# A change to a kernel

A Trainium2 kernel in Tile for eight cores. Each change is traced through the code before it is run; then its result is given, and at the end why.

## The inputs

From the reference program:

~~~python
kernel_name = 'mk_macaron_d1_jaxref_r4_05bff1'
~~~

The reference program's inputs, by name, type and shape, before any split over the cores:

~~~text
L0_attn_x: bfloat16 [2, 2048, 256]
L0_attn_Wp: bfloat16 [256, 40]
L0_attn_bp: bfloat16 [40]
L0_attn_Wv: bfloat16 [256, 256]
L0_attn_Wo: bfloat16 [256, 256]
L0_ffn_attn_nw: bfloat16 [256]
L0_ffn_attn_nb: bfloat16 [256]
L0_ffn_wg: bfloat16 [256, 8]
L0_ffn_inter_w: bfloat16 [8, 256, 1024]
L0_ffn_inter_b: bfloat16 [8, 1024]
L0_ffn_output_w: bfloat16 [8, 1024, 256]
L0_ffn_output_b: bfloat16 [8, 256]
L0_ffn_res_inter_w: bfloat16 [256, 1024]
L0_ffn_res_inter_b: bfloat16 [1024]
L0_ffn_res_output_w: bfloat16 [1024, 256]
L0_ffn_res_output_b: bfloat16 [256]
L0_ffn_res_coef: bfloat16 [256, 2]
~~~

## The kernel

This version passes the check below. Parts that the changes do not touch are left out, as marked.

~~~python
import concourse.bass as bass
import concourse.tile as tile
from concourse import mybir
F32 = mybir.dt.float32
F16 = mybir.dt.float16
BF16 = mybir.dt.bfloat16
I32 = mybir.dt.int32
U32 = mybir.dt.uint32
ALU = mybir.AluOpType
ACT = mybir.ActivationFunctionType
AX = mybir.AxisListType
GROUPS = [list(range(8))]
CORES = ("core_a", "core_b", "hbm")
def input_shard_spec():
    return {
        "L0_attn_x": ("core_a", ("core_b", "hbm"), None),
        "L0_ffn_inter_w": (CORES, None, None),
        "L0_ffn_inter_b": (CORES, None),
        "L0_ffn_output_w": (CORES, None, None),
        "L0_ffn_output_b": (CORES, None),
    }
class Kernel:
    def __init__(self, tc, ins, outs):
        self.tc, self.nc, self.ins, self.out = tc, tc.nc, ins, outs[0]
    def constants(self, cp):
        nc, ins = self.nc, self.ins
        pid = nc.partition_id()
        xv = ins["L0_attn_x"][0, :, :].rearrange("(i p) c -> p i c", p=128)
        self.xbf = cp.tile([128, 4, 256], BF16, name="xbf")
        self.wgc = cp.tile([128, 2, 10], BF16, name="wgc_bf")
        self.colb = cp.tile([128, 20], BF16, name="colb")
        def column(lo, n, name, eng):
            src = ins[name][:] if len(ins[name].shape) == 1 else ins[name][0, :]
            eng.dma_start(out=self.colb[:, lo:lo + n], in_=src.rearrange("(k p) -> p k", p=128))
        nc.sync.dma_start(out=self.xbf[:, 0:2, :], in_=xv[:, 0:2, :])
        nc.scalar.dma_start(out=self.xbf[:, 2:4, :], in_=xv[:, 2:4, :])
        column(0, 2, "L0_ffn_attn_nw", nc.sync)
        nc.scalar.dma_start(out=self.wgc[:, :, 0:8], in_=ins["L0_ffn_wg"].rearrange("(k p) e -> p k e", p=128))
        column(2, 2, "L0_ffn_attn_nb", nc.sync)
        nc.scalar.dma_start(out=self.wgc[:, :, 8:10], in_=ins["L0_ffn_res_coef"].rearrange("(k p) e -> p k e", p=128))
        late_loads = []
        def load(name, shape, src, late=False):
            t = cp.tile(shape, BF16, name=name)
            if late:
                late_loads.append((t, src))
            else:
                nc.sync.dma_start(out=t[:], in_=src)
            return t
        def load_late(lo, hi):
            for t, src in late_loads[lo:hi]:
                first = t[0:1, 0:1] if len(t.shape) == 2 else t[0:1, 0, 0:1]
                nc.gpsimd.memset(first, 0.0)
                nc.sync.dma_start(out=t[:], in_=src)
        self.load_late = load_late
        column(12, 8, "L0_ffn_res_inter_b", nc.sync)
        self.rw1 = load("rw1", [128, 2, 1024], ins["L0_ffn_res_inter_w"].rearrange("(k p) n -> p k n", p=128))
        column(4, 8, "L0_ffn_inter_b", nc.sync)
        self.ew1 = load("ew1", [128, 2, 1024], ins["L0_ffn_inter_w"].rearrange("o (k p) n -> p (o k) n", p=128), late=True)
        self.ew2 = load("ew2", [128, 8, 256], ins["L0_ffn_output_w"].rearrange("o (k p) n -> p (o k) n", p=128), late=True)
        self.eb2 = load("eb2", [128, 256], ins["L0_ffn_output_b"][0, :].partition_broadcast(128), late=True)
        self.wv = load("wv", [128, 2, 256], ins["L0_attn_Wv"].rearrange("(k p) n -> p k n", p=128), late=True)
        self.wp = load("wp", [128, 2, 40], ins["L0_attn_Wp"].rearrange("(k p) n -> p k n", p=128), late=True)
        self.bp = load("bp", [128, 40], ins["L0_attn_bp"][:].partition_broadcast(128), late=True)
        self.rw2 = load("rw2", [128, 8, 256], ins["L0_ffn_res_output_w"].rearrange("(k p) n -> p k n", p=128), late=True)
        self.rb2 = load("rb2", [128, 256], ins["L0_ffn_res_output_b"][:].partition_broadcast(128), late=True)
        self.wo = load("wo", [128, 2, 256], ins["L0_attn_Wo"].rearrange("(k p) n -> p k n", p=128), late=True)
        ones = cp.tile([128, 128], F32, name="ones")
        nc.gpsimd.memset(ones[:], 1.0)
        def tile(name, shape, dt=F32, fill=None):
            t = cp.tile(shape, dt, name=name)
            if fill is not None:
                nc.gpsimd.memset(t[:], fill)
            return t
        def select(name, dt, op):
            t = tile(name, [128, 128], dt)
            nc.gpsimd.affine_select(out=t[:], in_=ones[:], compare_op=op, fill=0.0, base=0, pattern=[[1, 128]], channel_multiplier=-1)
            return t
        def ramp(ap, step, n, base=0, mult=0):
            nc.gpsimd.iota(ap, pattern=[[step, n]], base=base, channel_multiplier=mult, allow_small_or_imprecise_dtypes=True)
        self.fill = cp.tile([128, 512], BF16, name="fill")
        nc.vector.memset(self.fill[:], 0.5)
        self.idb = select("idb", BF16, ALU.is_equal)
        self.half = tile("half", [128, 4], fill=-0.5)
        self.epsr = tile("epsr", [128, 2], fill=1e-5)
        nc.gpsimd.memset(self.epsr[:, 1:2], 1e-17)
        self.onesb = tile("onesb", [1, 128], BF16, fill=1.0)
        self.ones256b = tile("ones256b", [128, 128], BF16, fill=1.0 / 256.0)
        ones256 = tile("ones256", [128, 128], fill=1.0 / 256.0)
        self.rev8 = tile("rev8", [128, 8])
        ramp(self.rev8[:], -1, 8, base=8)
        self.id16 = select("id16", F16, ALU.is_equal)
        self.id32 = select("id32", F32, ALU.is_equal)
        self.zero = tile("zero", [32, 128], fill=0.0)
        self.io16 = tile("io16", [32, 512], F16)
        ramp(self.io16[:], 1, 512)
        self.g1 = tile("g1", [64, 512], F16)
        self.g3 = tile("g3", [32, 512], F16)
        self.row = tile("row", [64, 130], F16)
        self.nrow = tile("nrow", [32, 130], F16)
        self.cols = tile("cols", [128, 20])
        self.myrev = tile("myrev", [128, 1])
        self.bw = tile("bw", [128, 10])
        self.gh = tile("gh", [128, 2, 10], F16)
        self.gl = tile("gl", [128, 2, 10], F16)
        gw = tile("gw", [128, 2, 10])
        w32 = tile("w32", [128, 2, 10])
        bcol = tile("bcol", [128, 2, 128])
        self.mpre = tile("mpre", [32, 4, 128], F16)
        self.wcol = tile("wcol", [128, 1])
        io32 = tile("io32", [32, 32])
        jcol = tile("jcol", [32, 1])
        wf = tile("wf", [128, 4, 32], F16)
        def setup_gate(ps):
            def scaled(k):
                nc.vector.tensor_scalar(out=gw[:, k, :], in0=w32[:, k, :], scalar1=self.cols[:, k:k + 1], scalar2=None, op0=ALU.mult)
            def shifts(k):
                nc.vector.tensor_copy(bcol[:, k, :], self.cols[:, 2 + k:3 + k].to_broadcast([128, 128]))
            def step0():
                nc.vector.tensor_copy(self.cols[:, 0:4], self.colb[:, 0:4])
                nc.vector.tensor_copy(w32[:], self.wgc[:])
            def step1():
                scaled(0)
                scaled(1)
                self.pm = ps.tile([128, 10], F32, name="pm", tag="sm")
                for k in range(2):
                    nc.tensor.matmul(self.pm[:], lhsT=ones256[:], rhs=gw[:, k, :], start=k == 0, stop=k == 1)
            def step2():
                shifts(0)
                shifts(1)
                self.pmb = ps.tile([128, 10], F32, name="pmb", tag="po", bufs=2)
                for k in range(2):
                    nc.tensor.matmul(self.pmb[:], lhsT=bcol[:, k, :], rhs=w32[:, k, :], start=k == 0, stop=k == 1)
                self.spin(5)
            def step3():
                nc.vector.tensor_tensor(out=gw[:], in0=gw[:], in1=self.pm[:].unsqueeze(1).to_broadcast([128, 2, 10]), op=ALU.subtract)
                nc.vector.tensor_copy(self.gh[:], gw[:])
                nc.vector.tensor_tensor(out=self.gl[:], in0=gw[:], in1=self.gh[:], op=ALU.subtract)
            def step4():
                nc.vector.tensor_copy(self.bw[:], self.pmb[:])
            return step0, step1, step2, step3, step4
        self.setup_gate = setup_gate
        def constants_late():
            self.upper = select("upper", F32, ALU.is_gt)
            self.upperi = select("upperi", F32, ALU.is_ge)
            nc.gpsimd.memset(self.row[32:33, :], 0.0)
            nc.gpsimd.memset(self.row[32:33, 128:129], 1.0)
            ramp(self.row[0:32, 129:130], 0, 1, mult=128)
            ramp(self.nrow[:, 129:130], 0, 1, mult=-128)
            ramp(self.g1[32:33, :], 1, 512)
            ramp(io32[:], 1, 32)
            ramp(jcol[:], 0, 1, mult=1)
            self.ones16 = tile("ones16", [128, 1], F16, fill=1.0)
            self.upper16 = select("upper16", F16, ALU.is_gt)
        self.constants_late = constants_late
        def constants_attention():
            self.causal = select("causal", F16, ALU.is_ge)
            for d in range(5):
                nc.gpsimd.memset(wf[:, :, (1 << d):(2 << d)], sum(2.0 ** -k for k in range(d + 1, 6)) / 5.0)
            nc.gpsimd.memset(wf[:, :, 0:1], 0.0)
            nc.gpsimd.memset(self.snd[:, :, :, 32:33], 1.0)
            nc.gpsimd.memset(self.kf[:, :, 0:1], 1.0)
            nc.gpsimd.memset(self.kt[:], 0.0)
            nc.gpsimd.memset(self.qt[:], 0.0)
        self.constants_attention = constants_attention
        def setup_routing():
            nc.vector.tensor_copy(self.cols[:, 4:20], self.colb[:, 4:20])
            nc.vector.tensor_copy(self.myrev[:], self.rev8[:, bass.ds(pid, 1)])
        self.setup_routing = setup_routing
        def setup_blocks():
            mp4 = tile("mp4", [32, 4])
            nc.vector.tensor_scalar(out=mp4[:], in0=io32[:, bass.ds(pid * 4, 4)], scalar1=jcol[:], scalar2=None, op0=ALU.is_gt)
            nc.vector.tensor_copy(self.mpre[:], mp4[:].unsqueeze(2).to_broadcast([32, 4, 128]))
        self.setup_blocks = setup_blocks
        def setup_wcol(ps):
            pw = ps.tile([128, 128], F16, name="pw", tag="sm")
            nc.tensor.transpose(pw[:], wf[:].rearrange("p a f -> p (a f)"), self.id16[:])
            nc.vector.tensor_copy(self.wcol[:], pw[:, 0:1])
        self.setup_wcol = setup_wcol
    def stat_tiles(self, sp):
        self.st = sp.tile([128, 4, 6], F32, name="st")
        self.mv = sp.tile([128, 4, 2], F32, name="mv")
        self.sq = sp.tile([128, 2, 4], F32, name="sq")
        self.rs = sp.tile([128, 2, 4], F32, name="rs")
        self.nms = sp.tile([128, 4], F32, name="nms")
        self.dum = sp.tile([128, 2], F32, name="dum")
    def bn(self, xt, i):
        self.nc.vector.bn_stats(out=self.st[:, i, :], in_=xt[:, i, :])
    def ag(self, i):
        self.nc.vector.bn_aggr(out=self.mv[:, i, :], in_=self.st[:, i, :])
    def eps(self, lo, hi, e):
        nc = self.nc
        nc.vector.tensor_scalar(out=self.sq[:, e, lo:hi], in0=self.mv[:, lo:hi, 1], scalar1=self.epsr[:, e:e + 1], scalar2=None, op0=ALU.add)
    def pow(self, lo, hi, e):
        self.nc.gpsimd.tensor_tensor(out=self.rs[:, e, lo:hi], in0=self.sq[:, e, lo:hi], in1=self.half[:, lo:hi], op=ALU.pow)
    def neg_mean(self, lo, hi, e):
        self.nc.vector.scalar_tensor_tensor(out=self.nms[:, lo:hi], in0=self.mv[:, lo:hi, 0], scalar=-1.0, in1=self.rs[:, e, lo:hi],
                                            op0=ALU.mult, op1=ALU.mult)
    def spin(self, n, cols=512):
        spun = self.pool.tile([128, 512], F32, name="spun", tag="ph", bufs=3)
        for _ in range(n):
            self.nc.tensor.matmul(spun[:, 0:cols], lhsT=self.fill[:, 0:128], rhs=self.fill[:, 0:cols], start=True, stop=True)
    def load_table(self, func):
        self.nc.scalar.activation(out=self.dum[:, 1:2], in_=self.dum[:, 0:1], func=func)
    def normed(self, z16, xt, i, e):
        self.nc.scalar.activation(out=z16[:, i, :], in_=xt[:, i, :], func=ACT.Identity, scale=self.rs[:, e, i:i + 1], bias=self.nms[:, i:i + 1])
    def send_z(self, cc, n, z16, i):
        zv = self.zall[n][:, :].rearrange("(r i p) c -> i p r c", i=4, p=128)
        return cc.remote_dma_broadcast_einops(zv[i], z16[:, i, :], remote_sem=self.sems[3 * n], repeat="R p c -> S p R c", exact_deps=True)
    def front(self, sp, pp, cc, xt):
        nc = self.nc
        z16 = sp.tile([128, 4, 256], F16, name="z16")
        xp = pp.tile([128, 2, 512], BF16, name="xp", tag="tr", bufs=2)
# ... lines 213 to 217 left out
        xs = sp.tile([128, 2, 512], BF16, name="xs")
# ... lines 219 to 236 left out
        self.normed(z16, xt, 0, 1)
        self.inc_z = self.send_z(cc, 0, z16, 0)
        bn(xt, 3)
        gate[2]()
# ... lines 241 to 245 left out
        pw(3)
        self.inc_z += self.send_z(cc, 0, z16, 1)
        nm(2)
        self.normed(z16, xt, 2, 1)
# ... lines 250 to 254 left out
        lg = pp.tile([128, 4, 10], F32, name="lg", tag="sm")
# ... lines 256 to 260 left out
    def ffn(self, sp, pp, cc, n, xt, z16, lg, finish):
        nc, tc = self.nc, self.tc
        s_z, s_v, s_y = self.sems[3 * n:3 * n + 3]
        zall, yall, vall = self.zall[n], self.yall[n], self.vall[n]
        mv, rs, nms, cols = self.mv, self.rs, self.nms, self.cols
        lgs = sp.tile([128, 4, 10], F32, name="lgs")
        rs_all = rs[:, 1, :].unsqueeze(2).to_broadcast([128, 4, 10])
        if n == 0:
            nc.vector.tensor_tensor(out=lgs[:], in0=lg[:], in1=rs_all, op=ALU.mult)
        else:
            nc.vector.tensor_tensor(out=lgs[:], in0=lg[:], in1=self.lx[:], op=ALU.add)
            nc.vector.tensor_tensor(out=lgs[:], in0=lgs[:], in1=rs_all, op=ALU.mult)
        nc.vector.tensor_tensor(out=lgs[:], in0=lgs[:], in1=self.bw[:].unsqueeze(1).to_broadcast([128, 4, 10]), op=ALU.add)
        mx = sp.tile([128, 4, 2], F32, name="mx")
        nc.vector.tensor_reduce(out=mx[:, :, 0], in_=lgs[:, :, 0:8], axis=AX.X, op=ALU.max)
        oh = sp.tile([128, 4, 8], F32, name="oh")
# ... lines 277 to 280 left out
        vme = sp.tile([128, 4], F32, name="vme")
        nc.vector.tensor_reduce(out=vme[:], in_=oh[:], axis=AX.X, op=ALU.max)
        inc_v = cc.remote_dma_broadcast_einops(vall[:], vme[:], remote_sem=s_v, repeat="R p f -> S p R f")
        for i in (2, 3):
            self.inc_z += self.send_z(cc, n, z16, i)
        if n == 0:
            self.load_late(0, 3)
        cc.wait_inc(s_v, inc_v, acquire=[vall[:]])
        zt = pp.tile([128, 2, 512], F16, name="zt", tag="tr", bufs=2)
        for i in range(4):
# ... lines 291 to 294 left out
        at16 = sp.tile([128, 2, 512], F16, name="at16")
        def affine(dst, src, k, eng):
            if eng is nc.scalar:
                nc.scalar.activation(out=dst, in_=src, func=ACT.Identity, scale=cols[:, k:k + 1], bias=cols[:, 2 + k:3 + k])
            else:
                nc.vector.tensor_scalar(out=dst, in0=src, scalar1=cols[:, k:k + 1], scalar2=cols[:, 2 + k:3 + k], op0=ALU.mult, op1=ALU.add)
        self.spin(4)
        affine(at16[:, 0, :], zt[:, 0, :], 0, nc.scalar)
# ... lines 303 to 305 left out
        hr = sp.tile([128, 8, 512], F16, name="hid")
        def res1(m):
            ph = pp.tile([128, 512], F32, name="ph", bufs=3)
            for k in range(2):
                nc.tensor.matmul(ph[:], lhsT=self.rw1[:, k, m * 128:(m + 1) * 128], rhs=at16[:, k, :], start=k == 0, stop=k == 1)
            nc.scalar.activation(out=hr[:, m, :], in_=ph[:], func=ACT.Gelu_apprx_tanh, bias=cols[:, 12 + m:13 + m])
        pos = []
        def res2(h):
            pos.append(pp.tile([128, 2, 256], F32, name="pr", tag="tr", bufs=2))
            for u in range(2):
                for k in range(8):
                    i = 2 * h + u
                    nc.tensor.matmul(pos[h][:, u, :], lhsT=hr[:, k, i * 128:(i + 1) * 128], rhs=self.rw2[:, k, :], start=k == 0, stop=k == 7)
        res1(0)
        vflat = vall[:].rearrange("p r i -> p (r i)")
        vt = pp.tile([32, 128], F32, name="vt", tag="sm")
        nc.tensor.transpose(vt[:], vflat, self.id32[:])
        mt = sp.tile([32, 128], F32, name="mt")
        nc.vector.tensor_scalar(out=mt[:], in0=vt[:], scalar1=self.myrev[0:32, :], scalar2=None, op0=ALU.is_equal)
        cum = sp.tile([32, 128], F32, name="cum")
        nc.vector.tensor_tensor_scan(out=cum[:], data0=mt[:], data1=self.zero[:], initial=0.0, op0=ALU.add, op1=ALU.add)
        res1(1)
        pb = pp.tile([32, 2], F32, name="pb", tag="sm")
# ... lines 329 to 332 left out
        row, nrow, g1, g3 = self.row, self.nrow, self.g1, self.g3
        nc.gpsimd.tensor_scalar(out=nrow[:, 0:128], in0=cum[:], scalar1=-1.0, scalar2=0.0, op0=ALU.mult, op1=ALU.add)
        nc.vector.tensor_copy(row[0:32, 0:128], cum[:])
        nc.vector.tensor_scalar(out=g1[0:32, :], in0=self.io16[:], scalar1=pb[:, 0:1], scalar2=None, op0=ALU.is_ge)
# ... lines 337 to 339 left out
        ct = sp.tile([128, 4], F32, name="ct")
        tok = sp.tile([128, 4], U32, name="tok")
        junk = sp.tile([128, 128], F16, name="junk")
        xe = sp.tile([128, 4, 256], F16, name="xe")
        sels = []
        for h in range(2):
            sel = pp.tile([128, 2, 256], F32, name="sel", tag="tr", bufs=2)
# ... lines 347 to 351 left out
        for h, sel in enumerate(sels):
            for u in range(2):
                c = 2 * h + u
                nc.vector.tensor_scalar(out=junk[:], in0=sel[:, u, 0:128], scalar1=sel[:, u, 128:129], scalar2=None,
                                        op0=ALU.is_le, op1=ALU.add, accum_out=ct[:, c:c + 1])
                nc.vector.tensor_tensor(out=tok[:, c:c + 1], in0=sel[:, u, 129:130], in1=ct[:, c:c + 1], op=ALU.add)
        cc.wait_inc(s_z, self.inc_z, acquire=[zall[:, :]])
        for c in range(4):
            nc.gpsimd.indirect_dma_start(out=xe[:, c, :], out_offset=None, in_=zall[:, :],
# ... lines 361 to 363 left out
        oha = sp.tile([128, 8, 32], F16, name="oha")
        nc.vector.tensor_tensor(out=oha[:], in0=vflat.unsqueeze(1).to_broadcast([128, 8, 32]),
                                in1=self.rev8[:].unsqueeze(2).to_broadcast([128, 8, 32]), op=ALU.is_equal)
        oho = sp.tile([128, 4, 8], F16, name="oho")
# ... lines 368 to 376 left out
        pc = pp.tile([32, 8], F32, name="pc", tag="sm")
        for e in range(8):
            nc.tensor.matmul(pc[:, e:e + 1], lhsT=oha[:, e, :], rhs=self.ones16[:], start=True, stop=True)
        cnt = sp.tile([32, 8], F16, name="cnt")
        nc.vector.tensor_copy(cnt[:], pc[:])
        ae = sp.tile([128, 2, 512], F16, name="ae")
        he = sp.tile([128, 8, 512], F16, name="hide")
        ye = sp.tile([128, 4, 256], F16, name="ye")
        def load_half(h):
            xt_ = pp.tile([128, 2, 256], F16, name="xet", tag="tr", bufs=2)
            for u in range(2):
                for k in range(2):
                    nc.tensor.transpose(xt_[:, k, u * 128:(u + 1) * 128], xe[:, 2 * h + u, k * 128:(k + 1) * 128], self.id16[:])
            sl_ = slice(h * 256, (h + 1) * 256)
            for k in range(2):
                affine(ae[:, k, sl_], xt_[:, k, :], k, nc.vector)
        def first(h, m):
            ph = pp.tile([128, 256], F32, name="pf", tag="ph", bufs=3)
            for k in range(2):
                nc.tensor.matmul(ph[:], lhsT=self.ew1[:, k, m * 128:(m + 1) * 128], rhs=ae[:, k, h * 256:(h + 1) * 256],
                                 start=k == 0, stop=k == 1)
            nc.scalar.activation(out=he[:, m, h * 256:(h + 1) * 256], in_=ph[:], func=ACT.Gelu_apprx_tanh, bias=cols[:, 4 + m:5 + m])
        yv = yall[:, :].rearrange("(r i p) c -> i p r c", i=4, p=128)
        inc_y = 0
        def send_y(po, c):
            nc.vector.tensor_tensor(out=ye[:, c, :], in0=po[:, c % 2, :], in1=self.eb2[:], op=ALU.add)
            return cc.remote_dma_broadcast_einops(yv[c], ye[:, c, :], remote_sem=s_y, repeat="R p c -> S p R c", exact_deps=True)
        pse = {}
        def seconds(h, k):
            if k == 0:
                pse[h] = pp.tile([128, 2, 256], F32, name="po", bufs=2)
            for u in range(2):
                c = 2 * h + u
                nc.tensor.matmul(pse[h][:, u, :], lhsT=he[:, k, c * 128:(c + 1) * 128], rhs=self.ew2[:, k, :],
                                 start=k == 0 and u == 0, stop=k == 7, skip_group_check=True)
# ... lines 412 to 416 left out
        pl = pp.tile([128, 4, 8], F32, name="pl", tag="sm")
# ... lines 418 to 420 left out
        lsel = sp.tile([128, 4, 8], F32, name="lsel")
        nc.vector.tensor_tensor(out=lsel[:], in0=pl[:], in1=oho[:], op=ALU.mult)
        loc = sp.tile([128, 4], F32, name="loc")
        nc.vector.tensor_reduce(out=loc[:], in_=lsel[:], axis=AX.X, op=ALU.add)
        sl = sp.tile([128, 4], F32, name="sl")
        nc.vector.tensor_scalar(out=sl[:], in0=vme[:], scalar1=-512.0, scalar2=4096.0, op0=ALU.mult, op1=ALU.add)
        slot = sp.tile([128, 4], U32, name="slot")
        nc.vector.scalar_tensor_tensor(out=slot[:], in0=loc[:], scalar=511.0, in1=sl[:], op0=ALU.min, op1=ALU.add)
        nc.vector.tensor_reduce(out=mx[:, :, 1], in_=lgs[:, :, 8:10], axis=AX.X, op=ALU.max)
        es = sp.tile([128, 4, 10], F32, name="es")
        nc.vector.tensor_tensor(out=es[:, :, 0:8], in0=lgs[:, :, 0:8], in1=mx8, op=ALU.subtract)
        nc.vector.tensor_tensor(out=es[:, :, 8:10], in0=lgs[:, :, 8:10], in1=mx[:, :, 1:2].to_broadcast([128, 4, 2]), op=ALU.subtract)
        bsc = sp.tile([128, 4, 2], F32, name="bsc")
        nc.vector.tensor_scalar(out=bsc[:, :, 0], in0=rs[:, 0, :], scalar1=0.5, scalar2=1.0, op0=ALU.mult, op1=ALU.add)
        nc.vector.scalar_tensor_tensor(out=bsc[:, :, 1], in0=mv[:, :, 0], scalar=-0.5, in1=rs[:, 0, :], op0=ALU.mult, op1=ALU.mult)
        base = sp.tile([128, 4, 256], F32, name="base")
        for i in range(4):
            nc.gpsimd.tensor_scalar(out=base[:, i, :], in0=xt[:, i, :], scalar1=bsc[:, i, 0:1], scalar2=bsc[:, i, 1:2], op0=ALU.mult, op1=ALU.add)
        for m in range(2, 18):
            if m < 16:
# ... lines 441 to 448 left out
        sm = sp.tile([128, 4, 2], F32, name="sms")
        nc.vector.tensor_reduce(out=sm[:, :, 0], in_=es[:, :, 0:8], axis=AX.X, op=ALU.add)
        nc.vector.tensor_reduce(out=sm[:, :, 1], in_=es[:, :, 8:10], axis=AX.X, op=ALU.add)
        nc.vector.reciprocal(sm[:], sm[:])
        hc0 = sp.tile([128, 4], F32, name="hc0")
        wm = sp.tile([128, 4], F32, name="wm")
        nc.vector.scalar_tensor_tensor(out=hc0[:], in0=es[:, :, 8], scalar=0.5, in1=sm[:, :, 1], op0=ALU.mult, op1=ALU.mult)
        nc.vector.scalar_tensor_tensor(out=wm[:], in0=es[:, :, 9], scalar=0.5, in1=sm[:, :, 1], op0=ALU.mult, op1=ALU.mult)
        nc.vector.tensor_tensor(out=wm[:], in0=wm[:], in1=sm[:, :, 0], op=ALU.mult)
        nc.vector.scalar_tensor_tensor(out=wm[:], in0=loc[:], scalar=512.0, in1=wm[:], op0=ALU.is_lt, op1=ALU.mult)
        for i in range(4):
            nc.vector.scalar_tensor_tensor(out=base[:, i, :], in0=self.rb2[:], scalar=hc0[:, i:i + 1], in1=base[:, i, :],
                                           op0=ALU.mult, op1=ALU.add)
        res2(0)
        if n == 0:
# ... lines 464 to 466 left out
        if n == 0:
            self.spin(10)
        cc.wait_inc(s_y, inc_y, acquire=[yall[:, :]])
        me = sp.tile([128, 4, 256], F16, name="me")
        for i in range(4):
            nc.gpsimd.indirect_dma_start(out=me[:, i, :], out_offset=None, in_=yall[:, :],
                                         in_offset=bass.IndirectOffsetOnAxis(ap=slot[:, i:i + 1], axis=0))
        for i in range(4):
            nc.vector.scalar_tensor_tensor(out=base[:, i, :], in0=pos[i // 2][:, i % 2, :], scalar=hc0[:, i:i + 1], in1=base[:, i, :],
                                           op0=ALU.mult, op1=ALU.add)
        finish(me, wm, base)
    def setup_lead(self, sp, pp):
        nc = self.nc
        pm = pp.tile([128, 512], F32, name="pm2", tag="ph", bufs=3)
        self.wvc = sp.tile([128, 2, 256], F16, name="wvc")
        self.wpc = sp.tile([128, 2, 40], F16, name="wpc")
        for w, o, wc, n in ((self.wp, 256, self.wpc, 40), (self.wv, 0, self.wvc, 256)):
            for k in range(2):
                nc.tensor.matmul(pm[:, o:o + n], lhsT=self.ones256b[:], rhs=w[:, k, :], start=k == 0, stop=k == 1)
        pms = sp.tile([128, 296], F32, name="pms")
        nc.scalar.activation(out=pms[:], in_=pm[:, 0:296], func=ACT.Copy)
        for w, o, wc, n in ((self.wp, 256, self.wpc, 40), (self.wv, 0, self.wvc, 256)):
            nc.gpsimd.tensor_tensor(out=wc[:], in0=w[:], in1=pms[:, o:o + n].unsqueeze(1).to_broadcast([128, 2, n]), op=ALU.subtract)
    def lead_turn(self, sp, pp, i):
        nc = self.nc
        ht = pp.tile([128, 2, 128], F16, name="ht", tag="tr", bufs=2)
        for k in range(2):
            nc.tensor.transpose(ht[:, k, :], self.h16[:, i, k * 128:(k + 1) * 128], self.id16[:])
        hts = sp.tile([128, 2, 128], F16, name="hts", bufs=4)
        nc.scalar.activation(out=hts[:], in_=ht[:], func=ACT.Copy)
        return hts
    def lead_product(self, pp, hts):
        nc = self.nc
        pv = pp.tile([128, 512], F32, name="pv", tag="ph", bufs=3)
        for k in range(2):
            nc.tensor.matmul(pv[:, 256:296], lhsT=hts[:, k, :], rhs=self.wpc[:, k, :], start=k == 0, stop=k == 1)
        for k in range(2):
            nc.tensor.matmul(pv[:, 0:256], lhsT=hts[:, k, :], rhs=self.wvc[:, k, :], start=k == 0, stop=k == 1)
        return pv
    def lead_values(self, pv, i, eng):
        nc, rs = self.nc, self.rs[:, 0, i:i + 1]
        out, src = self.snd[:, :, i, 0:32], pv[:, 0:256].rearrange("p (h d) -> p h d", h=8)
        if eng is nc.scalar:
            nc.scalar.activation(out=out, in_=src, func=ACT.Copy, scale=rs)
        else:
            nc.vector.tensor_scalar(out=out, in0=src, scalar1=rs, scalar2=None, op0=ALU.mult)
    def lead_paths(self, sp, pv, i):
        nc = self.nc
        lin = sp.tile([128, 40], F32, name="lin", bufs=2)
        nc.vector.scalar_tensor_tensor(out=lin[:], in0=pv[:, 256:296], scalar=self.rs[:, 0, i:i + 1], in1=self.bp[:], op0=ALU.mult, op1=ALU.add)
        nc.scalar.activation(out=self.snd[:, :, i, 33:38], in_=lin[:].rearrange("p (h d) -> p h d", h=8), func=ACT.Tanh, scale=0.5)
    def exchange_heads(self, cc):
        snd = self.snd
        s = self.sems[6]
        inc = cc.remote_dma_broadcast_einops(self.rcv[:].rearrange("p (r i) f -> p r (i f)", r=8), snd[:].rearrange("p s i f -> p s (i f)"),
                                             remote_sem=s, rearrange="R P S F -> S P R F")
        cc.wait_inc(s, inc, acquire=[self.rcv[:]])
    def attend(self, sp, pp, ppool):
        nc, kf, kt, qt, rcv, cs = self.nc, self.kf, self.kt, self.qt, self.rcv, self.cs
        offs = [0, 512, 1024, 896]
        def features(eng, b):
            t = slice(16 * b, 16 * b + 16)
            for d in range(5):
                w = 1 << d
                eng.tensor_tensor(out=kf[:, t, w:2 * w], in0=kf[:, t, 0:w],
                                        in1=rcv[:, t, 33 + d:34 + d].to_broadcast([128, 16, w]), op=ALU.mult)
        def flip(t0, n, pk):
            for x in range(n):
                nc.tensor.transpose(pk[0:32, x, :], kf[:, t0 + x, :], self.id16[:])
        def take(t0, n, pk, x=0):
            nc.vector.tensor_copy(qt[0:32, t0:t0 + n, :], pk[0:32, x:x + n, :])
        def keys(t0, n, eng):
            eng.tensor_scalar(out=kt[0:32, t0:t0 + n, :], in0=qt[0:32, t0:t0 + n, :], scalar1=self.wcol[0:32, :], scalar2=0.0, op0=ALU.mult, op1=ALU.add)
        def bounded(step):
            if step == 0:
                self.okc = sp.tile([128, 2], F32, name="okc")
                nc.vector.tensor_reduce(out=self.okc[:, 0:1], in_=rcv[:, :, 33:38], axis=AX.XY, op=ALU.max, apply_absolute_value=True)
                self.okh = sp.tile([128, 1], F16, name="okh")
                nc.vector.tensor_scalar(out=self.okh[:], in0=self.okc[:, 0:1], scalar1=1.0, scalar2=None, op0=ALU.is_le)
                t = pp.tile([1, 1], F32, name="tp")
                nc.tensor.matmul(t[:], lhsT=self.okh[:], rhs=self.ones16[:], start=True, stop=True)
                self.okn = sp.tile([1, 1], I32, name="okn")
                nc.vector.tensor_copy(self.okn[:], t[:])
            else:
                self.bounded = nc.values_load(self.okn[:], engines=self.branching, min_val=0, max_val=128)
        chunks = []
# ... lines 553 to 555 left out
        avs = pp.tile([128, 2, 4, 64], F32, name="av", bufs=1)
        def score(n):
# ... lines 558 to 561 left out
            def mm(dst, j, lo):
                nc.tensor.matmul(dst, lhsT=kt[:, j, :], rhs=qall[:, lo:512], start=True, stop=True)
            s = psum[n] = pp.tile([128, 2, 512], F32, name="s", bufs=3)
# ... lines 565 to 568 left out
            elif c == "b":
                mm(s[:, 0, 0:256], q0 + 2, 256)
            else:
                for u in range(2):
                    mm(s[:, u, :], 16 * b + c + u, 0)
        def exponent(n):
            nb, c = chunks[n]
            if nb not in state:
                state[nb] = (ppool.tile([128, 12, 512], F16, name="full"), ppool.tile([128, 1280], F16, name="diag"))
# ... lines 578 to 583 left out
            elif c == "b":
                nc.scalar.activation(out=diag[:, 1024:1280], in_=s[:, 0, 0:256], func=ACT.Exp)
                nc.vector.tensor_tensor(out=diag[:, 1024:1152], in0=diag[:, 1024:1152], in1=self.causal[:], op=ALU.mult)
            else:
                nc.scalar.activation(out=full[:, c:c + 2, :], in_=s[:], func=ACT.Exp)
        def values(n):
# ... lines 590 to 595 left out
            if c == "a" or c == "b":
                for t in ((0, 1, 3) if c == "a" else (2,)):
                    for i in range(t, 4):
                        o = offs[t] + (i - t) * 128
                        todo.append((i, diag[:, o:o + 128], 4 * Q + t))
            else:
                todo = [(i, full[:, c + u, i * 128:(i + 1) * 128], c + u) for u in range(2) for i in range(4)]
            av = avs[:, nb % 2]
# ... lines 604 to 606 left out
            if final:
                q0 = 16 * b + 4 * Q
                rc = ppool.tile([128, 4, 1], F32, name="rc")
                nc.vector.reciprocal(rc[:], av[:, :, 32:33])
                nc.vector.tensor_tensor(out=cs[:, q0:q0 + 4, :], in0=av[:, :, 0:32], in1=rc[:].to_broadcast([128, 4, 32]), op=ALU.mult)
        def x_logits(step):
            if step < 4:
                part = (self.h16, self.l16)[step // 2]
                t = pp.tile([128, 2, 256], F16, name="tp")
                for u in range(2):
                    i = 2 * (step % 2) + u
                    for k in range(2):
                        nc.tensor.transpose(t[:, k, u * 128:(u + 1) * 128], part[:, i, k * 128:(k + 1) * 128], self.id16[:])
                if step % 2 == 0:
                    self.xs2[step // 2] = sp.tile([128, 2, 512], F16, name="xs2%d" % (step // 2))
                lo = 256 * (step % 2)
                nc.vector.tensor_copy(self.xs2[step // 2][:, :, lo:lo + 256], t[:])
            elif step == 4:
                t = pp.tile([128, 4, 10], F32, name="tp")
# ... lines 626 to 632 left out
            elif step == 5:
                t = pp.tile([128, 2, 256], BF16, name="tp")
# ... lines 635 to 637 left out
                self.wot = sp.tile([128, 2, 256], BF16, name="wot")
                nc.vector.tensor_copy(self.wot[:], t[:])
            else:
                t = pp.tile([128, 2, 10], F32, name="tp")
# ... lines 642 to 649 left out
        pka = pp.tile([128, 4, 512], F16, name="pka", tag="s", bufs=3)
        pkb = pp.tile([128, 16, 128], F16, name="pkb", tag="s", bufs=3)
# ... lines 652 to 659 left out
        pk = pp.tile([128, 8, 128], F16, name="tp")
# ... lines 661 to 666 left out
        def later(x):
            tiles[x] = pp.tile([128, 8, 128], F16, name="tp")
            flip(16 + 4 * x, 4, tiles[x])
            take(16 + 4 * x, 4, tiles[x])
            keys(16 + 4 * x, 4, nc.gpsimd)
        for x in range(4):
            steps[3 + 2 * x] = lambda x=x: later(x)
        for x in range(7):
            steps[11 + x] = lambda x=x: x_logits(x)
        N = len(chunks)
        steps[18] = lambda: bounded(0)
        steps[20] = lambda: bounded(1)
        for n in range(N):
            exponent(n)
            if n in (0, 1):
                steps[n]()
            if n + 2 < N:
                score(n + 2)
            if n > 0:
                values(n - 1)
            if n > 1 and n in steps:
                steps[n]()
        values(N - 1)
    def attend_shifted(self, sp, pp):
        nc, tc, kt, qt, rcv, cs = self.nc, self.tc, self.kt, self.qt, self.rcv, self.cs
        at = sp.tile([128, 2048], F32, name="at")
        nc.gpsimd.iota(at[:], pattern=[[1, 2048]], base=0, channel_multiplier=0, allow_small_or_imprecise_dtypes=True)
        last = sp.tile([128, 16], F32, name="last")
        nc.gpsimd.iota(last[:], pattern=[[128, 16]], base=0, channel_multiplier=1, allow_small_or_imprecise_dtypes=True)
        low = sp.tile([128, 2048], F32, name="low")
        top = sp.tile([128, 2], F32, name="top")
        row = sp.tile([128, 16, 128], F16, name="prow")
        turned = sp.tile([128, 16, 128], F16, name="pturn")
        with tc.For_i(0, 2) as b:
            with tc.For_i(0, 16) as j:
                nc.vector.tensor_scalar(out=low[:], in0=at[:], scalar1=last[:, bass.ds(j, 1)], scalar2=-3e38, op0=ALU.is_gt, op1=ALU.mult)
                for h in range(2):
                    s = pp.tile([128, 2, 512], F32, name="s", bufs=3)
                    for x in range(2):
                        nc.tensor.matmul(s[:, x, :], lhsT=qt[:, bass.ds(b * 16 + j, 1), :].rearrange("f o t -> f (o t)"),
                                         rhs=kt[:, bass.ds(b * 16 + (8 * h + 4 * x), 4), :].rearrange("f o t -> f (o t)"), start=True, stop=True)
                    part = low[:, h * 1024:(h + 1) * 1024]
                    nc.vector.tensor_tensor(out=part, in0=s[:].rearrange("p a k -> p (a k)"), in1=part, op=ALU.add)
                nc.vector.tensor_reduce(out=top[:, 0:1], in_=low[:], axis=AX.X, op=ALU.max)
                nc.vector.tensor_scalar(out=top[:, 1:2], in0=top[:, 0:1], scalar1=-1.0, scalar2=None, op0=ALU.mult)
                nc.scalar.activation(out=row[:].rearrange("p a k -> p (a k)"), in_=low[:], func=ACT.Exp, bias=top[:, 1:2])
                t = pp.tile([128, 16, 128], F16, name="s", bufs=3)
                for x in range(16):
                    nc.tensor.transpose(t[:, x, :], row[:, x, :], self.id16[:])
                nc.vector.tensor_copy(turned[:], t[:])
                av = pp.tile([128, 2, 4, 64], F32, name="av", bufs=1)
                for x in range(16):
                    nc.tensor.matmul(av[:, 0, 0, 0:33], lhsT=turned[:, x, :], rhs=rcv[:, bass.ds(b * 16 + x, 1), 0:33].rearrange("p o f -> p (o f)"),
                                     start=x == 0, stop=x == 15)
                nc.vector.reciprocal(top[:, 1:2], av[:, 0, 0, 32:33])
                nc.vector.tensor_scalar(out=cs[:, bass.ds(b * 16 + j, 1), :].rearrange("p o f -> p (o f)"), in0=av[:, 0, 0, 0:32], scalar1=top[:, 1:2],
                                        scalar2=None, op0=ALU.mult)
    def merge(self, sp, pp, cc, xt, xo):
        nc = self.nc
        s = self.sems[7]
        inc = cc.remote_dma_broadcast_einops(self.cr[:].rearrange("p r i d -> p r (i d)"), self.cs[:].rearrange("p (s i) d -> p s (i d)", s=8),
                                             remote_sem=s, rearrange="R P S F -> S P R F")
        cc.wait_inc(s, inc, acquire=[self.cr[:]])
        z16 = sp.tile([128, 4, 256], F16, name="z16")
        lg = pp.tile([128, 4, 10], F32, name="lg", tag="sm")
        ctss = []
        self.spin(5)
        cta = sp.tile([128, 4, 2, 4, 32], F16, name="cta")
        for i in range(4):
            nc.vector.tensor_copy(cta[:, i], self.cr[:, :, i, :].rearrange("p (k r) d -> p k r d", k=2))
        def turn(i):
            pt = pp.tile([128, 2, 128], F16, name="pt", tag="tr", bufs=2)
            for k in range(2):
                nc.tensor.transpose(pt[:, k, :], cta[:, i, k, :, :].rearrange("p r d -> p (r d)"), self.id16[:])
            cts = sp.tile([128, 2, 128], F16, name="cts", bufs=4)
            nc.scalar.activation(out=cts[:], in_=pt[:], func=ACT.Copy)
            ctss.append(cts)
        def project(i):
            cts = ctss[i]
            po = pp.tile([128, 256], F32, name="pq", tag="po", bufs=2)
            for k in range(2):
                nc.tensor.matmul(po[:], lhsT=cts[:, k, :], rhs=self.wo[:, k, :], start=k == 0, stop=k == 1)
            nc.vector.tensor_tensor(out=xo[:, i, :], in0=po[:], in1=xt[:, i, :], op=ALU.add)
        bn, ag = lambda i: self.bn(xo, i), self.ag
        def root(i):
            self.eps(i, i + 1, 1)
            self.pow(i, i + 1, 1)
        def norm(i):
            self.neg_mean(i, i + 1, 1)
            self.normed(z16, xo, i, 1)
        turn(0)
        turn(1)
        project(0)
        bn(0)
        turn(2)
        project(1)
        ag(0)
        bn(1)
        root(0)
        turn(3)
        project(2)
        ag(1)
        bn(2)
        root(1)
        project(3)
        ag(2)
        norm(0)
        self.inc_z = self.send_z(cc, 1, z16, 0)
        bn(3)
        root(2)
        norm(1)
        ag(3)
        self.inc_z += self.send_z(cc, 1, z16, 1)
        root(3)
        norm(2)
        norm(3)
        for i in range(4):
            for t, g in enumerate((self.wgh, self.wgl)):
                for k in range(2):
                    nc.tensor.matmul(lg[:, i, :], lhsT=ctss[i][:, k, :], rhs=g[:, k, :], start=t == 0 and k == 0, stop=t == 1 and k == 1)
        self.spin(6)
        return z16, lg
    def run(self):
        nc, tc = self.nc, self.tc
        eng = mybir.EngineType
        order = dict(engines={eng.PE, eng.Activation, eng.DVE, eng.Pool})
        self.order = [(0, 3), (0, 0), (0, 2), (0, 1), (1, 0), (1, 3), (1, 1), (1, 2)]
        with tc.sbuf_pool(name="cp", bufs=1) as cp, tc.sbuf_pool(name="sp", bufs=1) as sp:
            self.zall = [nc.dram_tensor("zall%d" % n, [4096, 256], F16) for n in range(2)]
            self.yall = [nc.dram_tensor("yall%d" % n, [4096, 256], F16) for n in range(2)]
            self.vall = [cp.tile([128, 8, 4], F32, name="vall%d" % n) for n in range(2)]
            self.snd = cp.tile([128, 8, 4, 38], F16, name="snd")
            self.rcv = cp.tile([128, 32, 38], F16, name="rcv")
            self.cs = cp.tile([128, 32, 32], F16, name="cs")
            self.cr = cp.tile([128, 8, 4, 32], F16, name="cr")
            self.kf = cp.tile([128, 32, 32], F16, name="kf")
            self.kt = cp.tile([128, 32, 128], F16, name="kt")
            self.qt = cp.tile([128, 32, 128], F16, name="qt")
            self.lx = cp.tile([128, 4, 10], F32, name="lx")
            self.wgh = cp.tile([128, 2, 10], F16, name="wgh")
            self.wgl = cp.tile([128, 2, 10], F16, name="wgl")
            self.xs2 = {}
            every = cp.tile([128, 8, 4, 256], BF16, name="every")
            x1 = self.x1 = cp.tile([128, 4, 256], F32, name="x1")
            x2 = cp.tile([128, 4, 256], F32, name="x2")
            self.h16 = cp.tile([128, 4, 256], F16, name="h16")
            self.l16 = cp.tile([128, 4, 256], F16, name="l16")
            fin = cp.tile([128, 4, 256], BF16, name="fin")
            shared = [a[:, :] for a in self.zall + self.yall] + [v[:] for v in self.vall]
            shared += [self.rcv[:], self.cr[:], every[:]]
            with tc.collective(replica_groups=GROUPS, shared_outs=shared, sems=12) as cc:
                self.sems = cc.sems
                with tc.psum_pool(name="psf0", bufs=1, reuse_waits="tile") as pp, tc.manual_schedule(**order):
                    self.stat_tiles(sp)
                    self.pool = pp
                    self.constants(cp)
                    nc.vector.memset(self.dum[:], 0.0)
                    self.load_table(ACT.Gelu_apprx_tanh)
                    z16, lg = self.front(sp, pp, cc, self.xbf)
                    def finish0(me, wm, base):
                        def total(i):
                            nc.vector.scalar_tensor_tensor(out=x1[:, i, :], in0=me[:, i, :], scalar=wm[:, i:i + 1], in1=base[:, i, :],
                                                           op0=ALU.mult, op1=ALU.add)
                        bn, ag = lambda i: self.bn(x1, i), self.ag
                        def root(lo, hi):
                            self.eps(lo, hi, 0)
                            self.pow(lo, hi, 0)
                        def half(i):
                            nc.scalar.activation(out=self.h16[:, i, :], in_=x1[:, i, :], func=ACT.Copy)
                        turn = lambda i: self.lead_turn(sp, pp, i)
                        product = lambda t: self.lead_product(pp, t)
                        values = lambda pv, i: self.lead_values(pv, i, nc.scalar)
                        paths = lambda pv, i: self.lead_paths(sp, pv, i)
                        total(0)
                        half(0)
                        bn(0)
                        t0 = turn(0)
                        p0 = product(t0)
                        total(1)
                        half(1)
                        ag(0)
                        bn(1)
                        t1 = turn(1)
                        p1 = product(t1)
                        ag(1)
                        root(0, 2)
                        total(2)
                        half(2)
                        bn(2)
                        t2 = turn(2)
                        p2 = product(t2)
                        values(p0, 0)
                        ag(2)
                        root(2, 3)
                        total(3)
                        nc.gpsimd.tensor_copy(self.h16[:, 3, :], x1[:, 3, :])
                        bn(3)
                        paths(p0, 0)
                        values(p1, 1)
                        t3 = turn(3)
                        ag(3)
                        root(3, 4)
                        paths(p1, 1)
                        p3 = product(t3)
                        values(p2, 2)
                        paths(p2, 2)
                        paths(p3, 3)
                        self.lead_values(p3, 3, nc.vector)
                    self.ffn(sp, pp, cc, 0, self.xbf, z16, lg, finish0)
                    self.exchange_heads(cc)
                    self.spin(8)
                with tc.psum_pool(name="psa", bufs=1, reuse_waits="tile") as pp, tc.sbuf_pool(name="pp", bufs=2) as ppool, tc.manual_schedule(**order):
                    self.branching = mybir.ALL_ENGINES
                    self.attend(sp, pp, ppool)
                    with tc.If(self.bounded < 128):
                        self.attend_shifted(sp, pp)
                    self.load_table(ACT.Gelu_apprx_tanh)
                with tc.psum_pool(name="psf1", bufs=1, reuse_waits="tile") as pp, tc.manual_schedule(**order):
                    self.pool = pp
                    z16, lg = self.merge(sp, pp, cc, x1, x2)
                    o = self.out.rearrange("b t d -> (b t) d").rearrange("(r i p) d -> p i r d", r=8, p=128)
                    def finish1(me, wm, base):
                        for i in range(4):
                            emit1(i, me, wm, base)
                    def emit1(i, me, wm, base):
                        nc.vector.scalar_tensor_tensor(out=fin[:, i, :], in0=me[:, i, :], scalar=wm[:, i:i + 1], in1=base[:, i, :],
                                                       op0=ALU.mult, op1=ALU.add)
                        s = self.sems[8 + i]
                        inc = cc.remote_dma_broadcast_einops(every[:, :, i, :], fin[:, i, :], remote_sem=s, repeat="R p c -> S p R c")
                        cc.wait_inc(s, inc, acquire=[every[:, :, i, :]])
                        (nc.sync if i % 2 == 0 else nc.scalar).dma_start(out=o[:, i, :, :], in_=every[:, :, i, :])
                    self.ffn(sp, pp, cc, 1, x2, z16, lg, finish1)
def kernel(tc, ins, outs):
    Kernel(tc, ins, outs).run()
~~~

## The check

Each version is built for the chip and then run in the instruction-level simulator with its race detector on. The run must end, and the outputs must be finite and agree with the reference within bounds. A version can fail by a data race, a semaphore race, a deadlock, NaN or inf, wrong values, a read of memory that it has not written, or a refusal by the build. The simulator fills memory that was never written with NaN and refuses most reads of bytes that still belong to an earlier tile. Tile gives a tile its slot at its first write; tiles of one tag take their slots in the order in which the code first writes them, while other ready work may be reordered; a deadlock over slots is found when the kernel is built.

## Change 1, to the kernel above

~~~diff
--- before.py
+++ after.py
@@ -1,6 +1,7 @@
 import concourse.bass as bass
 import concourse.tile as tile
 from concourse import mybir
+from concourse.replica_groups import get_cc_xor_peer_info
 F32 = mybir.dt.float32
 F16 = mybir.dt.float16
 BF16 = mybir.dt.bfloat16
@@ -25,6 +26,7 @@
     def constants(self, cp):
         nc, ins = self.nc, self.ins
         pid = nc.partition_id()
+        self.rank = nc.sync.partition_id()
         xv = ins["L0_attn_x"][0, :, :].rearrange("(i p) c -> p i c", p=128)
         self.xbf = cp.tile([128, 4, 256], BF16, name="xbf")
         self.wgc = cp.tile([128, 2, 10], BF16, name="wgc_bf")
@@ -786,6 +788,18 @@
                     nc.tensor.matmul(lg[:, i, :], lhsT=ctss[i][:, k, :], rhs=g[:, k, :], start=t == 0 and k == 0, stop=t == 1 and k == 1)
         self.spin(6)
         return z16, lg
+    def to_rank_0(self, cc, every, part):
+        for arm in self.tc.SwitchCoreId([mybir.EngineType.Pool], n=128):
+            r = arm.logical % 8
+            for i in part:
+                s = self.sems[8 + i]
+                if r:
+                    to = get_cc_xor_peer_info(arm.logical, r)
+                    cc.remote_dma(every[:, r, i, :], every[:, 0, i, :], remote_sem=s, pid=to.peer_pid, routing_id=to.peer_routing_id,
+                                  dma_engine_mask=to.peer_dma_mask)
+                else:
+                    inc = sum(get_cc_xor_peer_info(arm.logical ^ x, x).peer_dma_mask.bit_count() for x in range(1, 8))
+                    cc.wait_inc(s, inc, acquire=[every[:, 1:8, i, :]])
     def run(self):
         nc, tc = self.nc, self.tc
         eng = mybir.EngineType
@@ -811,7 +825,6 @@
             x2 = cp.tile([128, 4, 256], F32, name="x2")
             self.h16 = cp.tile([128, 4, 256], F16, name="h16")
             self.l16 = cp.tile([128, 4, 256], F16, name="l16")
-            fin = cp.tile([128, 4, 256], BF16, name="fin")
             shared = [a[:, :] for a in self.zall + self.yall] + [v[:] for v in self.vall]
             shared += [self.rcv[:], self.cr[:], every[:]]
             with tc.collective(replica_groups=GROUPS, shared_outs=shared, sems=12) as cc:
@@ -886,15 +899,14 @@
                     z16, lg = self.merge(sp, pp, cc, x1, x2)
                     o = self.out.rearrange("b t d -> (b t) d").rearrange("(r i p) d -> p i r d", r=8, p=128)
                     def finish1(me, wm, base):
-                        for i in range(4):
-                            emit1(i, me, wm, base)
-                    def emit1(i, me, wm, base):
-                        nc.vector.scalar_tensor_tensor(out=fin[:, i, :], in0=me[:, i, :], scalar=wm[:, i:i + 1], in1=base[:, i, :],
-                                                       op0=ALU.mult, op1=ALU.add)
-                        s = self.sems[8 + i]
-                        inc = cc.remote_dma_broadcast_einops(every[:, :, i, :], fin[:, i, :], remote_sem=s, repeat="R p c -> S p R c")
-                        cc.wait_inc(s, inc, acquire=[every[:, :, i, :]])
-                        (nc.sync if i % 2 == 0 else nc.scalar).dma_start(out=o[:, i, :, :], in_=every[:, :, i, :])
+                        for part in ((0, 1), (2,), (3,)):
+                            for i in part:
+                                nc.vector.scalar_tensor_tensor(out=every[:, 0, i, :], in0=me[:, i, :], scalar=wm[:, i:i + 1], in1=base[:, i, :],
+                                                               op0=ALU.mult, op1=ALU.add)
+                            self.to_rank_0(cc, every, part)
+                        with tc.If(self.rank < 1):
+                            for i in range(4):
+                                nc.sync.dma_start(out=o[:, i, :, :], in_=every[:, :, i, :])
                     self.ffn(sp, pp, cc, 1, x2, z16, lg, finish1)
 def kernel(tc, ins, outs):
     Kernel(tc, ins, outs).run()
~~~

### Trace

1. The diff, hunk by hunk.
   - An import of `get_cc_xor_peer_info`.
   - `self.rank = nc.sync.partition_id()` in `constants`: a register value on the SP queue.
   - A new method `to_rank_0`: a switch over core id on Pool with 128 arms. Each arm holds either `cc.remote_dma` from `every[:, 0, i, :]` into `every[:, r, i, :]` or `cc.wait_inc` on `self.sems[8 + i]`.
   - `fin`, [128, 4, 256] BF16, is removed.
   - `finish1` writes `every[:, 0, i, :]` on VectorE and calls `to_rank_0` for parts (0, 1), (2,), (3,). It then stores all four slices of `o` from SP under `tc.If(self.rank < 1)`. The broadcast, the per-core wait and the ACT stores go.

2. Space and names. `fin` took 4 × 256 × 2 = 2048 bytes per partition, and no new tile appears, so SBUF shrinks. The only uses of `fin` were in `emit1`, which is removed with it. `every` has 8 × 4 × 256 elements per partition and is listed in `shared` through `every[:]`, so it stays a legal remote target.

3. Who writes `every` on each core? The old broadcast filled `every[:, R, i, :]` on each receiver. Now VectorE writes block 0 on every core, and remote writes fill blocks 1 to 7 on the target only.
   - Core 0, i = 0: VectorE writes `every[:, 0, 0, :]`, this core's own rows, which belong to rank 0 in `o[:, i, r, :]`.
   - Core 3, i = 0: VectorE writes its own block 0, and the send puts it in block r = 3 of the peer.
   - Core 7, i = 3: block 0 goes to block 7 of the peer.
   
   On core 0, block 0 is thus local and blocks 1 to 7 are remote. No remote write touches a block 0, so the VectorE writes and the arriving writes never meet.

4. Which peer is it? `get_cc_xor_peer_info(arm.logical, r)` with r = `arm.logical % 8` names the core whose id is logical xor r. For logical 3, 3 xor 3 = 0; for 7, 7 xor 7 = 0; for 13, r = 5 and 13 xor 5 = 8, the first core of that eight. All sends of a group go to its core of rank 0. The existing use `self.rev8[:, bass.ds(pid, 1)]` over eight columns shows that `partition_id` runs from 0 to 7 here, so `self.rank < 1` picks the same core as `r == 0`.

5. Does the wait count match the increments? The receiver sums `get_cc_xor_peer_info(arm.logical ^ x, x).peer_dma_mask.bit_count()` for x = 1 to 7. For logical 0 and x = 3 that is the call with (3, 3), which is the call that core 3 makes for its own `dma_engine_mask`. For x = 7 it is (7, 7), again the sender's call. So the seven terms are the seven senders' masks, one bit per engine. The Trainium skill's DMA page says that each participating engine's last descriptor posts a strongly ordered +1 after its data. If the remote form counts the same way, the total is met only when all seven have landed. The body of `remote_dma` is not printed, so an extra excess increment cannot be excluded from the code.

6. Can different increments meet one wait? Sems 8, 9, 10, 11 serve i = 0, 1, 2, 3, and each is used once in the run: the FFN calls use 0 to 5, and the two exchanges use 6 and 7. The wait asks for the full sum of all increments that semaphore receives, so no partial set can satisfy it. On cores 1 to 7 nobody increments or waits on these four.

7. Is the send ordered after the VectorE write? The write of `every[:, 0, i, :]` precedes `to_rank_0` in code, and the DMA names the same region, so Tile tracks the read after the write. The switch runs on Pool, a queue that may issue DMAs. For part (0, 1), both VectorE writes precede the switch. Later writes go to slices 2 and 3 and do not overlap those in flight.

8. Is the store ordered after the arrivals? `wait_inc` acquires `every[:, 1:8, i, :]` inside the core-0 arm on Pool. The SP store reads `every[:, :, i, :]`, which overlaps that acquire and the VectorE block. Tile therefore has both dependencies to carry into the `If`. The wait sits in the arm of rank 0 and the reader in a later block; the switch is a unit for scheduling, so the reader comes after all arms. On cores 1 to 7 the store is skipped, so unfilled blocks are not read.

9. Can Pool stall in a cycle? Core 0's Pool blocks on sems 8 and 9 until cores 1 to 7 send slices 0 and 1. Those sends need each core's `me`, gathered after `cc.wait_inc(s_y, inc_y, ...)`. Core 0's y sends precede its own `finish` in code, as do its four gathers into `me`. VectorE's writes for slices 2 and 3 need only `me`, `wm` and `base`, all formed earlier. No sender waits on core 0 after that point, so part (2,) and then part (3,) follow without a cycle. `self.order` names Pool, so the manual order keeps the switches in that sequence.

10. What leaves with `emit1`? The removed waits also told cores 1 to 7 that all their peers' slices had arrived. Those cores now issue their sends and skip the stores. `every[:, 0, i, :]` is not rewritten afterwards, so an unfinished read at the sender finds stable bytes. The receiver waits for the arrivals.

11. Operands. VectorE writes BF16 into SBUF from an F16, an F32 scalar and an F32 tensor, with the same operand types as before; only the output address changes, to a slice on a 512-byte boundary. The DMA is SBUF to SBUF with dim 0 as partitions and equal shapes [128, 256]. The SP stores do not cast beyond what the old ones did.

12. Which cores must give the output? Before, every core stored the full `o`; now only rank 0 does. `o` covers all eight ranks' rows, so rank 0's copy is complete: 4 stores × 8 blocks × 128 rows = 4096 rows. The printed code holds no specification of the output's placement. If the check reads another core's copy, that copy was never written. The design that routes everything to rank 0 fits a result read there, though nothing printed settles it.

13. Weighing. No certain fault was found in addresses, counts, order or space. The riskiest new access is the SP store of `every[:, 1:8, i, :]` on rank 0, closed by `cc.wait_inc(s, inc, acquire=[every[:, 1:8, i, :]])` with the sum of the senders' own masks. The remaining doubts are the output on cores 1 to 7 and the builder's treatment of a wait and a send in separate arms. The forecast is a pass, with the unwritten outputs as the main reserve.

Verdict before the run: it passes the check (chance of passing: 69 in 100).

### Result

The version passed the check.

## Why change 1 passed

A near version read memory that it had not written, or went out of bounds:

~~~text
concourse.bass_interp.WorkerFailure: Worker process crashed during simulation: 2 (exit code 1), 4 (exit code 1), 5 (exit code 1), 7 (exit code 1)
Worker 2 raised RuntimeError: Attempt to read data for sbuf tensor every_112 (id: 18) accessed memory that's partially uninitialized
(The other workers' errors are in this exception's `raised`, and on stderr.)
~~~

From that version to this one:

~~~diff
--- before.py
+++ after.py
@@ -27,4 +27,5 @@
         nc, ins = self.nc, self.ins
         pid = nc.partition_id()
+        self.rank = nc.sync.partition_id()
         xv = ins["L0_attn_x"][0, :, :].rearrange("(i p) c -> p i c", p=128)
         self.xbf = cp.tile([128, 4, 256], BF16, name="xbf")
@@ -904,6 +905,7 @@
                                                                op0=ALU.mult, op1=ALU.add)
                             self.to_rank_0(cc, every, part)
-                            for i in part:
-                                (nc.sync if i % 2 == 0 else nc.scalar).dma_start(out=o[:, i, :, :], in_=every[:, :, i, :])
+                        with tc.If(self.rank < 1):
+                            for i in range(4):
+                                nc.sync.dma_start(out=o[:, i, :, :], in_=every[:, :, i, :])
                     self.ffn(sp, pp, cc, 1, x2, z16, lg, finish1)
 def kernel(tc, ins, outs):
~~~

The riskiest access is the final store, which reads all eight blocks of `every[:, :, i, :]`. Only rank 0 ever holds all eight: each core writes its block 0 on VectorE, and `to_rank_0` sends that block to `every[:, r, i, :]` of the rank 0 core alone. On cores 1 to 7, blocks 1 to 7 are never written.

`with tc.If(self.rank < 1):` keeps the read on the one core where they are filled. There `cc.wait_inc(s, inc, acquire=[every[:, 1:8, i, :]])` declares the count; the call itself holds no engine, but later reads of the acquired region wait for it, and the SP stores are such reads. `inc` sums the bits of the seven senders' own masks, so the count is complete only when all seven slices have landed.

The near version lacked `self.rank` and the `If`: every core ran `in_=every[:, :, i, :]`. Its message, a read of `every_112` that is "partially uninitialized", fits a core with block 0 written and the rest not; the crashed workers listed, 2, 4, 5 and 7, are all outside rank 0. The deciding rule, that never-written memory may as a rule not be read, comes from the check and the message.

On a chip. No chip run of this version is shown, and a pass in the simulator leaves that open.

The trace in hindsight. Step 8 decided it: "On cores 1 to 7 the store is skipped, so unfilled blocks are not read."

Step 9 is false in "Core 0's Pool blocks on sems 8 and 9": `wait_inc` executes nothing by default, and later accesses of `every[:, 1:8, i, :]` wait. Step 8's "`wait_inc` acquires `every[:, 1:8, i, :]` inside the core-0 arm on Pool" places that wait on Pool too; the SP stores carry it. Step 10's "The removed waits also told cores 1 to 7" is right only for their stores and for the end of the kernel, where every announced count is waited for. Step 6's "On cores 1 to 7 nobody increments or waits on these four" is false: the arms announce different totals, so the join pads those cores up to the largest, and the end of the kernel waits for it. Step 9's "`self.order` names Pool" is false as well: `self.order` is the list of attention chunks, and the local `order = dict(engines={eng.PE, eng.Activation, eng.DVE, eng.Pool})` names Pool.

Step 5 left the increments of `remote_dma` open and step 12 the unwritten outputs of cores 1 to 7; the pass settles both for this check. Step 13 ranked the right access.

To carry over. When a broadcast becomes a gather to one core, check that every later read of the blocks sent by the peers is confined to the core that receives them, and that the acquire there covers all of them.
